# A change to a kernel

A Trainium2 kernel in Tile. Each change is traced through the code before it is run; then its result is given, and at the end why.

## The inputs

From the reference program:

~~~python
kernel_name = 'mk_adj_preln_d2_adj_512_d5d6c1'
def setup_inputs(seed: int = 0):
    np.random.seed(seed)
    _w = jnp.asarray
    def _rec_inputs():
        import jax
        import jax.numpy as jnp
        _gk = jax.random.key(seed)
        x = -0.0002928 + 1 * jax.random.normal(jax.random.fold_in(_gk, 1), (64, 256, 512), jnp.float32)
        _w = (1.0 + jnp.arange(256, dtype=jnp.float32)) ** -0.5
        _w = _w / _w.mean()
        _pij = jnp.clip(0.0625 * _w[:, None] * _w[None, :], 0.0, 1.0)
        _a = jax.random.uniform(jax.random.fold_in(_gk, 2), (256, 256)) < _pij
        _af = _a.astype(jnp.float32)
        adj = _af
        return x, adj
    x, adj = _rec_inputs()
    def _L0_gnn_setup():
        import jax, jax.numpy as jnp
        import numpy as np
        B, N, D, H = (4, 2048, 512, 8)
        HD = D // H
        key = jax.random.key(seed)
        ks = jax.random.split(key, 10)
        x = jax.random.normal(ks[0], (B, N, D), dtype=jnp.float32)
        adj = (jax.random.uniform(ks[1], (N, N)) < 0.1).astype(jnp.float32)
        s = 1.0 / np.sqrt(D)
        Wq = jax.random.normal(ks[2], (D, D), dtype=jnp.float32) * s
        Wk = jax.random.normal(ks[3], (D, D), dtype=jnp.float32) * s
        Wv = jax.random.normal(ks[4], (D, D), dtype=jnp.float32) * s
        Wo = jax.random.normal(ks[5], (D, D), dtype=jnp.float32) * s
        bq = jnp.zeros((D,), jnp.float32)
        bk = jnp.zeros((D,), jnp.float32)
        bv = jnp.zeros((D,), jnp.float32)
        bo = jnp.zeros((D,), jnp.float32)
        return {'x': x, 'adj': adj, 'Wq': Wq, 'bq': bq, 'Wk': Wk, 'bk': bk, 'Wv': Wv, 'bv': bv, 'Wo': Wo, 'bo': bo}
    _L0_gnn_all = _L0_gnn_setup()
    _L0_gnn_in = {k: v for k, v in _L0_gnn_all.items() if k in ('Wq', 'bq', 'Wk', 'bk', 'Wv', 'bv', 'Wo', 'bo', )}
    del _L0_gnn_all
    def _L1_gnn_setup():
        import jax, jax.numpy as jnp
        import numpy as np
        ALPHA = 0.2
        key = jax.random.key(seed)
        k0, k1, k2, k3 = jax.random.split(key, 4)
        B, N, C, F = (64, 1024, 512, 512)
        x = jax.random.normal(k0, (B, N, C), dtype=jnp.float32)
        W = jax.random.normal(k1, (C, F), dtype=jnp.float32) * (1.414 / np.sqrt(C + F))
        a = jax.random.normal(k2, (2 * F, 1), dtype=jnp.float32) * (1.414 / np.sqrt(2 * F + 1))
        beta = jnp.ones((1,), dtype=jnp.float32)
        mask = (jax.random.uniform(k3, (N, N)) < 0.3).astype(jnp.float32)
        return {'x': x, 'W': W, 'a': a, 'beta': beta, 'mask': mask}
    _L1_gnn_all = _L1_gnn_setup()
    _L1_gnn_in = {k: v for k, v in _L1_gnn_all.items() if k in ('W', 'a', 'beta', )}
    del _L1_gnn_all
    return {
        "x": x,
        "adj": adj,
        "L0_gnn_Wq": _L0_gnn_in["Wq"],
        "L0_gnn_bq": _L0_gnn_in["bq"],
        "L0_gnn_Wk": _L0_gnn_in["Wk"],
        "L0_gnn_bk": _L0_gnn_in["bk"],
        "L0_gnn_Wv": _L0_gnn_in["Wv"],
        "L0_gnn_bv": _L0_gnn_in["bv"],
        "L0_gnn_Wo": _L0_gnn_in["Wo"],
        "L0_gnn_bo": _L0_gnn_in["bo"],
        "L1_gnn_W": _L1_gnn_in["W"],
        "L1_gnn_a": _L1_gnn_in["a"],
        "L1_gnn_beta": _L1_gnn_in["beta"],
    }
~~~

## The kernel

This version passes the check below. Parts that the changes do not touch are left out, as marked.

~~~python
from contextlib import ExitStack
import concourse.bass as bass
import concourse.tile as tile
from concourse import mybir
from concourse.masks import make_identity
from concourse._compat import with_exitstack
F32 = mybir.dt.float32
I32 = mybir.dt.int32
AF = mybir.ActivationFunctionType
ALU = mybir.AluOpType
AX = mybir.AxisListType
ENG = mybir.EngineType
PSUM = bass.MemoryType.PSUM
P = 128
# ... lines 15 to 18 left out
def kernel_body(ctx: ExitStack, tc: tile.TileContext, x, adj, wq, bq, wk, bk, wv, bv, wo, bo, w, a, beta, out):
    nc = tc.nc
    B, N, D = x.shape
    H = 8
    HD = D // H
    HH = HD // 2
    NT = N // P
    DC = D // P
    QSCALE = 1.0 / 8.0
    NP = B // 2
    assert HD == 64 and N == 256 and D == 512 and B % 2 == 0 and NP > 4
    const = ctx.enter_context(tc.tile_pool(name="const", bufs=1))
# ... lines 31 to 37 stand in the diff
        return pools["ps"].tile([P, 512], F32, tag="ps", name=name, bufs=8)
    def two(ps):
        return ps.rearrange("p (j n) -> p j n", j=2)
    main = ExitStack()
    pools["sb"] = main.enter_context(tc.tile_pool(name="sb", bufs=1))
    pools["ps"] = main.enter_context(tc.tile_pool(name="ps", bufs=1, space=PSUM))
    XT, A, QK, V, PT, PP, OT, Y, H2, SC, ATT, ET = ({} for _ in range(12))
# ... lines 45 to 51 stand in the diff
    make_identity(nc, ident)
    ones = const.tile([P, P], F32, name="ones")
    nc.gpsimd.memset(ones, 1.0)
    mhalf = const.tile([P, 2 * NT], F32, name="mhalf")
    nc.gpsimd.memset(mhalf, -0.5)
    acc = const.tile([P, N], F32, name="acc")
    nc.gpsimd.memset(acc, 0.0)
    gsums = const.tile([P, B * NT], F32, name="gsums")
    def rows_in_order(src):
        return src.rearrange("(r c p) f -> r p c f", r=2, c=2)
    def wo_rows(src):
        return src.rearrange("(q i s d) f -> q i d s f", q=2, i=4, s=2, d=HH)
    def weight(name, src, permuted=False):
        raw = const.tile([P, 3, 2, N], F32, name=f"{name}_b")
        b12 = blk("set", f"{name}_b12")
        tt = const.tile([P, 4, 2, N], F32, name=f"{name}_t")
        def fetch(*which):
            for j in which:
                dst, r, f = ((raw[:, 0], 0, 0), (raw[:, 1], 1, 0), (b12, 0, 1), (raw[:, 2], 1, 1))[j]
                if permuted:
                    for i in range(4):
                        nc.sync.dma_start(dst[i * HH:(i + 1) * HH], wo_rows(src)[r, i, :, :, f * N:(f + 1) * N])
                else:
                    nc.sync.dma_start(dst, rows_in_order(src)[r, :, :, f * N:(f + 1) * N])
        b11, b21, b22 = (raw[:, i] for i in range(3))
        t1, t2, t3, t4 = (tt[:, i] for i in range(4))
        def sums():
# ... lines 79 to 82 left out
        return {1: b11, 2: b21, 3: b22, 4: t4, 5: t1, 6: t2, 7: t3}, b12, fetch, sums
    def column(name, src):
        t = const.tile([P, DC], F32, name=name)
        with nc.allow_non_contiguous_dma(reason="a bias, once"):
            nc.sync.dma_start(t, src.rearrange("(c p) -> p c", p=P))
        return t
    WQ, _, wq_fetch, wq_sums = weight("wq", wq)
    WK, _, wk_fetch, wk_sums = weight("wk", wk)
    wq_fetch(0)
    wk_fetch(0)
    load(0, 1)
# ... lines 94 to 100 left out
    WV, _, wv_fetch, wv_sums = weight("wv", wv)
    wv_fetch(*range(4))
    betai = const.tile([P, 3 * P], F32, name="betai")
    war = const.tile([P, 2, D], F32, name="war")
    maskT = const.tile([P, NT, N], F32, name="maskT")
    bo2 = const.tile([P, D], F32, name="bo2")
    def mask_rows():
        m = blk("e", "mask")
        nc.vector.tensor_scalar(m, adj_sb, -1.0, 1.0, ALU.mult, ALU.add)
        nc.scalar.activation(m, m, AF.Exp, scale=-1.0e9)
        return m
    def masks(m):
        ps = bank("maskt")
# ... lines 114 to 116 left out
        nc.vector.tensor_copy(maskT, ps)
    def along(ps, cols):
        for c, col in enumerate(cols):
            nc.tensor.transpose(ps[:, c * P:(c + 1) * P], col.to_broadcast([P, P]), ident)
    def project_b():
        WO, b12, fetch, sums = weight("wo", wo, True)
# ... lines 123 to 125 left out
        with nc.allow_non_contiguous_dma(reason="a bias, once"):
            bv_v = bv.rearrange("(q i s d) -> i d q s", q=2, i=4, s=2, d=HH)
# ... lines 128 to 137 left out
                        cbs.append(sb([P, 2, P], "rec", f"bvb_{c}"))
# ... lines 139 to 148 left out
    def project_a():
        blocks_w, b12, fetch, sums = weight("w", w)
        fetch(*range(4))
        sums()
# ... lines 153 to 157 left out
        for j in range(2):
            aj.append(sb([P, D], "y", f"a_{j}", BUFS["y"]))
            nc.sync.dma_start(aj[j], a[j * D:(j + 1) * D, 0].partition_broadcast(P))
        def part(n):
            if n < 4:
                j = n // 2
                for c in (2 * (n % 2), 2 * (n % 2) + 1):
                    for f in range(2):
                        b = ((WW[1], b12), (WW[2], WW[3]))[c // 2][f]
                        prod = sb([P, N], "rec", f"prod_{j}_{c}_{f}")
                        nc.vector.scalar_tensor_tensor(prod, b[:, c % 2, :], 1.0, aj[j][:, f * N:(f + 1) * N],
                                                       op0=ALU.mult, op1=ALU.mult, accum_out=wa[:, j, c, f:f + 1])
            elif n == 4:
                nc.vector.tensor_tensor(wa[:, :, :, 0], wa[:, :, :, 0], wa[:, :, :, 1], ALU.add)
                nc.gpsimd.memset(betai, 0.0)
                nc.vector.tensor_scalar(betai[:, P:2 * P], ident, bt, None, ALU.mult)
            else:
                for j in range(2):
                    ps = bank(f"pwa_{j}")
# ... lines 177 to 180 left out
    def stats(key, n, i, f, src):
        if key not in MV:
            MV[key] = (sb([P, n, 2, 6], f"st{n}", f"st_{key}"), sb([P, n, 2], f"mv{n}", f"mv_{key}"))
        nc.vector.bn_stats(MV[key][0][:, i, f, :], src)
    def scales(key, pieces):
        st, mv = MV.pop(key)
# ... lines 187 to 189 left out
        rstd = sb([P, n], f"rstd{n}", f"rstd_{key}")
        mr = sb([P, n], f"mr{n}", f"mr_{key}")
        nc.gpsimd.tensor_scalar(rstd, mv[:, :, 1], EPS, 1.0, ALU.add, ALU.mult)
        nc.gpsimd.tensor_tensor(rstd, rstd, mhalf[:, :n], ALU.pow)
        nc.gpsimd.tensor_tensor(mr, mv[:, :, 0], rstd, ALU.mult)
        return rstd, mr
    def minus(mr, key):
        n = mr.shape[1]
        nmr = sb([P, n], f"nmr{n}", f"nmr_{key}")
        nc.scalar.mul(nmr, mr, -1.0)
        return nmr
    class Unit:
        def __init__(self, name, mm):
            self.name, self.mm = name, mm
        def p(self, i):
            if i in (2, 3):
                self.mm(i, self.a if i == 2 else self.b, False)
                return
            ps = bank(f"{self.name}_p{i}")
            setattr(self, {1: "a", 4: "d", 5: "b", 6: "k", 7: "k"}[i], ps)
            self.mm(i, ps, True)
            if i == 1:
                self.u2 = blk("u", f"{self.name}_u2")
                nc.scalar.copy(self.u2, two(ps))
            if i == 6:
                nc.vector.tensor_tensor(self.u2, two(ps), self.u2, ALU.add)
            if i == 7:
                self.u3 = blk("u", f"{self.name}_u3")
                nc.vector.tensor_tensor(self.u3, two(ps), self.u2, ALU.add)
    def blocks(key, name):
        s = A[key] = {"name": name}
        return s
    def combine_31(s, a21, a22, tag="set"):
# ... lines 223 to 230 stand in the diff
    def combine_4(s):
        s[3] = blk(s["tag"], f"s4_{s['name']}")
        nc.vector.tensor_tensor(s[3], s[2], s[6], ALU.subtract)
    BLOCK = (1, 2, "a21", 4)
    def x_stats(p, i):
        stats(f"x{p}", 2 * NT, i, 0, XT[2 * p + i // NT, i % NT])
    def x_normal(p, sc, i):
        xt = XT[2 * p + i // NT, i % NT]
        nc.scalar.activation(xt, xt, AF.Identity, bias=sc[1][:, i:i + 1], scale=sc[0][:, i:i + 1])
    def x_t_graph(p, gi):
        s = A.get(("h", p)) or blocks(("h", p), f"h{p}")
        s["ps"] = []
        g = 2 * p + gi
        for half in range(2):
            ps = bank(f"tr_{g}_{half}")
            s["ps"].append(ps)
            for c in range(2):
                for t in range(NT):
                    f0 = (2 * half + c) * P
                    nc.tensor.transpose(ps[:, c * N + t * P:c * N + (t + 1) * P], XT[g, t][:, f0:f0 + P], ident)
            dst = s[BLOCK[2 * gi + half]] = blk("set", f"h_{g}_{half}")
            nc.scalar.activation(dst, two(ps), AF.Relu)
        for t in range(NT):
            XT.pop((g, t))
    def x_31(p):
        def relu_of(ps):
            return lambda dst, op, other: nc.vector.scalar_tensor_tensor(dst, two(ps), 0.0, other, op0=ALU.max, op1=op)
        combine_31(A["h", p], *map(relu_of, A["h", p]["ps"]))
    def x_t(p):
        x_t_graph(p, 0)
        x_t_graph(p, 1)
        x_31(p)
    class UnitQK(Unit):
        def __init__(self, p, ft):
            s = A["h", p]
            self.pair, self.ft = p, ft
            def mm(i, ps, start):
                for j, wj in enumerate((WQ, WK)):
                    for c in range(2):
                        nc.tensor.matmul(ps[:, j * N:(j + 1) * N], wj[i][:, c, ft * P:(ft + 1) * P], s[i][:, c, :],
                                         start=(start and j == 0 and c == 0), stop=(c == 1), skip_group_check=True)
            super().__init__(f"qk_{p}_{ft}", mm)
        def new(self, gi, fh):
            d = 2 * fh + self.ft
            dst = QK[2 * self.pair + gi, d] = blk("qk", f"qk_{2 * self.pair + gi}_{d}")
            return dst, (bq_sb[:, d:d + 1], bk_sb[:, d:d + 1])
        def put11(self):
            dst, bias = self.new(0, 0)
            for j in range(2):
                nc.scalar.activation(dst[:, j, :], self.a[:, j * N:(j + 1) * N], AF.Identity, bias=bias[j])
        def put(self, gi, fh, ps, u):
            dst, bias = self.new(gi, fh)
            for j in range(2):
                nc.vector.scalar_tensor_tensor(dst[:, j, :], ps[:, j * N:(j + 1) * N], bias[j], u[:, j, :],
                                               op0=ALU.add, op1=ALU.add)
        def put2(self):
            self.put(1, 1, self.b, self.u3)
            self.put(1, 0, self.d, self.u3)
        def put12(self):
            self.put(0, 1, self.b, self.u2)
# ... lines 291 to 297 left out
    class UnitV(Unit):
        def __init__(self, p):
            self.pair = p
            super().__init__(f"v_{p}", nodes_mm(A["h", p], WV))
        def new(self, gi, fh):
            dst = V[2 * self.pair + gi, fh] = blk("v", f"v_{2 * self.pair + gi}_{fh}")
            return dst
        def put11(self):
            nc.scalar.copy(self.new(0, 0), two(self.a))
        def put2(self):
            nc.vector.tensor_tensor(self.new(1, 1), two(self.b), self.u3, ALU.add)
# ... lines 309 to 331 stand in the diff
            for k in range(NT):
                for i in range(4):
                    c0 = i * HD + s * HH
# ... lines 335 to 351 stand in the diff
            s[i] = OT.pop((2 * p + gi, q))
        def of(src):
            return lambda dst, op, other: nc.gpsimd.tensor_tensor(dst, src, other, op)
        combine_31(s, of(s["a21"]), of(s[4]), tag)
    def residual(p, gi, fh, tag):
        g = 2 * p + gi
        r = Y[g, fh] = blk(tag, f"y_{g}_{fh}")
        nc.sync.dma_start(r, x[g].rearrange("(t p) c -> p t c", p=P)[:, :, fh * N:(fh + 1) * N])
        nc.gpsimd.tensor_tensor(r, r, bo2[:, fh * N:(fh + 1) * N].unsqueeze(1).to_broadcast([P, 2, N]), ALU.add)
    class UnitO(Unit):
        def __init__(self, p):
            self.pair = p
            super().__init__(f"o_{p}", nodes_mm(A["o", p], WO))
        def put11(self):
            y = Y[2 * self.pair, 0]
            nc.vector.tensor_tensor(y, two(self.a), y, ALU.add)
        def put(self, gi, fh, ps, u):
            y = Y[2 * self.pair + gi, fh]
            nc.vector.tensor_tensor(two(ps), two(ps), u, ALU.add)
            nc.vector.tensor_tensor(y, two(ps), y, ALU.add)
        def put2(self):
            y = Y[2 * self.pair + 1, 1]
            nc.vector.tensor_tensor(two(self.k), two(self.b), self.u3, ALU.add)
            nc.vector.tensor_tensor(y, two(self.k), y, ALU.add)
            self.put(1, 0, self.d, self.u3)
        def put12(self):
            self.put(0, 1, self.b, self.u2)
# ... lines 379 to 385 stand in the diff
            for f in range(2):
                nc.scalar.activation(h2[t][:, f * N:(f + 1) * N], Y[g, f][:, t, :], AF.Relu, bias=nmr[:, t:t + 1],
                                     scale=rstd[:, t:t + 1])
    def node_sums(g, t):
        for j in range(2):
            pr = sb([P, D], "c", f"pr_{g}_{t}_{j}", BUFS["c"])
            nc.vector.scalar_tensor_tensor(pr, H2[g][t], 1.0, war[:, j, :], op0=ALU.mult, op1=ALU.mult,
                                           accum_out=SC[g][:, t, j:j + 1])
    def gat_scores(g):
        sc = SC.pop(g)
        ps = bank(f"pe_{g}")
        along(ps, [sc[:, t, 1:2] for t in range(NT)])
        e = ATT[g] = blk("e", f"e_{g}")
        for t in range(NT):
            nc.vector.scalar_tensor_tensor(e[:, t, :], ps[:, :N], sc[:, t, 0:1], adj_sb[:, t, :], op0=ALU.add,
                                           op1=ALU.mult)
        nc.vector.scalar_tensor_tensor(e, e, ALPHA, e, op0=ALU.mult, op1=ALU.max)
    def gat_exp(g):
        for t in range(NT):
            i = NT * g + t
            nc.scalar.activation(ATT[g][:, t, :], ATT[g][:, t, :], AF.Exp, accum_out=gsums[:, i:i + 1])
    def gat_divide(e, sums, name):
        rec = sb([P, NT], "grec", f"grec_{name}", 3)
        nc.vector.reciprocal(rec, sums)
        for t in range(NT):
            nc.vector.scalar_tensor_tensor(e[:, t, :], e[:, t, :], rec[:, t:t + 1],
                                           betai[:, (1 - t) * P:(3 - t) * P], op0=ALU.mult, op1=ALU.add)
    def gat_t(g):
        e = ATT.pop(g)
        ET[g] = blk("eT", f"eT_{g}")
        ps = bank(f"at_{g}")
        for k in range(NT):
            for t in range(NT):
                nc.tensor.transpose(ps[:, k * N + t * P:k * N + (t + 1) * P], e[:, t, k * P:(k + 1) * P], ident)
        nc.scalar.copy(ET[g], two(ps))
    def z_graph(p, gi):
        s = A.get(("z", p)) or blocks(("z", p), f"z{p}")
        h2, eT = H2.pop(2 * p + gi), ET.pop(2 * p + gi)
        s["ps"] = []
        for half in range(2):
            ps = bank(f"pz_{p}_{gi}_{half}")
            s["ps"].append(ps)
            for f in range(2):
                fs = slice((2 * half + f) * P, (2 * half + f + 1) * P)
                for k in range(NT):
                    nc.tensor.matmul(ps[:, f * N:(f + 1) * N], h2[k][:, fs], eT[:, k, :],
                                     start=(k == 0), stop=(k == NT - 1))
            dst = s[BLOCK[2 * gi + half]] = blk("set", f"z_{p}_{gi}_{half}")
            nc.scalar.copy(dst, two(ps))
    def gat_z(p):
        z_graph(p, 0)
        z_graph(p, 1)
        z_31(p)
    def z_31(p):
        s = A["z", p]
        def of(ps):
# ... lines 442 to 462 stand in the diff
            self.elu(0, 0, two(self.a))
        def put2(self):
# ... lines 465 to 471 stand in the diff
            self.elu(1, 1, self.c, self.c, step)
            self.elu(1, 0, two(self.d), None, step)
        def put12(self):
            nc.vector.tensor_tensor(two(self.b), two(self.b), self.u2, ALU.add)
            self.elu(0, 1, two(self.b))
        def put12_finish(self):
            g = 2 * self.pair
            y = Y.pop((g, 1))
            v, m, o = (blk("v", f"{c}_{g}_1") for c in "vmo")
            for t in range(NT):
                nc.vector.tensor_tensor(v[:, t, :], self.b[:, t * N:(t + 1) * N], self.u2[:, t, :], ALU.add)
                nc.scalar.activation(m[:, t, :], v[:, t, :], AF.Exp)
            for t in range(NT):
                nc.vector.scalar_tensor_tensor(o[:, t, :], v[:, t, :], 0.0, y[:, t, :], op0=ALU.max, op1=ALU.add)
            for t in range(NT):
                nc.vector.scalar_tensor_tensor(o[:, t, :], m[:, t, :], 1.0, o[:, t, :], op0=ALU.min, op1=ALU.add)
                nc.sync.dma_start(out[g, t * P:(t + 1) * P, N:], o[:, t, :])
    def products(u, *which):
        for i in which:
            u.p(i)
            if i == 2:
                u.put11()
            if i == 5:
                u.put2()
            if i == 3:
                u.put12()
    SCALE = {}
    def x_scales(p):
        SCALE["x", p] = scales(f"x{p}", 1)
    def x_normals(p, *which):
        if 0 in which:
            rstd, mr = SCALE["x", p]
            SCALE["x", p] = rstd, minus(mr, f"x{p}")
        for i in which:
# ... lines 506 to 513 left out
    def y_scales(p):
        SCALE["y", p] = scales(f"y{p}", 2)
    def y_normal(p, gi):
        if gi == 1:
            rstd, mr = SCALE["y", p]
            SCALE["y", p] = rstd, minus(mr, f"y{p}")
        normal(2 * p + gi, *(c[:, NT * gi:NT * (gi + 1)] for c in SCALE["y", p]))
    def y_sums(p, gi, *which):
        for t in which:
            node_sums(2 * p + gi, t)
# ... lines 524 to 531 stand in the diff
        combine_4(s)
    flag = const.tile([1, 1], I32, name="flag")
    def in_range():
        bad = sb([P, 3], "bad", "bad", 1)
        for j, (src, op, bound) in enumerate(((acc, ALU.is_le, SAFE), (gsums, ALU.is_le, SAFE),
                                              (gsums, ALU.is_ge, 1.0 / SAFE))):
            ok = sb([P, N], "rec", f"ok_{j}")
            nc.vector.tensor_scalar(ok[:, :src.shape[-1]], src, bound, None, op)
            nc.vector.tensor_reduce(bad[:, j:j + 1], ok[:, :src.shape[-1]], AX.X, ALU.min)
        nc.vector.tensor_scalar(bad, bad, -1.0, 1.0, ALU.mult, ALU.add)
        return bad
    def count(bad):
        ps = bank("count")
        nc.tensor.matmul(ps[:1, :3], ones[:, :1], bad, start=True, stop=True)
# ... lines 546 to 548 left out
    def start():
        warm = bank("warm")
        for i in range(32):
            nc.tensor.transpose(warm[:, i % 4 * P:(i % 4 + 1) * P], ident, ident)
        def normals(g):
            for t in range(NT):
                stats(f"x0{g}", NT, t, 0, XT[g, t])
            rstd, mr = scales(f"x0{g}", 1)
            nmr = minus(mr, f"x0{g}")
            for t in range(NT):
                nc.scalar.activation(XT[g, t], XT[g, t], AF.Identity, bias=nmr[:, t:t + 1], scale=rstd[:, t:t + 1])
# ... lines 560 to 562 left out
        ua, ub, uv = UnitQK(0, 0), UnitQK(0, 1), UnitV(0)
        ua.p(1)
        wq_sums()
        ub.p(1)
# ... lines 567 to 569 left out
        combine_24(A["h", 0])
        load(1)
        wo_blocks, shift = project_b()
        products(ua, 2)
        products(ub, 2)
        m = mask_rows()
        products(ua, 4, 6)
        wv_sums()
        products(ua, 7, 5)
        products(ub, 4)
        products(ua, 3)
        for i in range(2 * NT):
            x_stats(1, i)
        x_scales(1)
        products(ub, 6)
        masks(m)
        products(ub, 7, 5)
# ... lines 587 to 671 stand in the diff
        x_normals(p + 1, 2, 3)
        uo.p(4)
# ... lines 674 to 773 stand in the diff
        uo.p(1)
        uo.p(4)
        y_sums(p - 1, 0, 0)
        combine_24(A["o", p])
        y_sums(p - 1, 0, 1)
        return uw, uo
    def end(uw, uo):
# ... lines 781 to 789 stand in the diff
        uw.finish(1, 0, nc.gpsimd)
        uw.finish(0, 1, nc.gpsimd)
        products(uo, 7)
        divide(p - 1)
        products(uo, 5)
        y_stats(g1, NT, 0, g1, 1)
        y_stats(g1, NT, 0, g1, 0)
# ... lines 797 to 817 stand in the diff
        gat_divide(ATT[g1], gsums[:, NT * g1:NT * g1 + NT], g1)
        uw.p(2)
        gat_scores(g0)
        gat_exp(g0)
        uw.p(7)
        gat_t(g1)
        uw.put11()
        uw.p(5)
        uw.put2_sums()
        combine_4(z)
# ... lines 828 to 836 stand in the diff
        uw.finish(0, 1, nc.gpsimd)
        bad = in_range()
        ps = A["z", p]["ps"]
        z_graph(p, 0)
# ... lines 841 to 847 stand in the diff
        uw.p(7)
        uw.p(5)
        uw.put2_sums()
        uw.p(2)
        uw.put2_elu()
        uw.put11()
        uw.finish(1, 1, nc.gpsimd)
        uw.finish(1, 0, nc.gpsimd)
        uw.finish(0, 0, nc.gpsimd)
        count(bad)
        uw.p(3)
        uw.put12_finish()
# ... lines 860 to 870 stand in the diff
        nmax = sb([P, NT], "gmax", f"gmax_{g}", 3)
        ssum = sb([P, NT], "gsum", f"gsum_{g}", 3)
        nc.vector.tensor_reduce(nmax, e, AX.X, ALU.max, negate=True)
        for t in range(NT):
            nc.scalar.activation(e[:, t, :], e[:, t, :], AF.Exp, bias=nmax[:, t:t + 1],
                                 accum_out=ssum[:, t:t + 1])
# ... lines 877 to 883 stand in the diff
            stats("fx", NT, t, 0, xt[:, t, :])
        rstd, mr = scales("fx", 1)
        nmr = minus(mr, "fx")
        for t in range(NT):
            nc.scalar.activation(xn[:, t, :], xt[:, t, :], AF.Identity, bias=nmr[:, t:t + 1], scale=rstd[:, t:t + 1])
        hT = sb([P, DC, N], "hT", "fhT", 1)
        for t in range(NT):
            ps = bank(f"ftr_{t}")
            for c in range(DC):
                nc.tensor.transpose(ps[:, c * P:(c + 1) * P], xn[:, t, c * P:(c + 1) * P], ident)
            nc.scalar.activation(hT[:, :, t * P:(t + 1) * P], ps.rearrange("p (c q) -> p c q", c=DC), AF.Relu)
        qk = []
        for j, bias in enumerate((bq_sb, bk_sb)):
            qk.append(sb([P, DC, N], f"qk{j}", f"fqk{j}", 1))
            for d in range(DC):
                ps = bank(f"fqk_{j}_{d}")
# ... lines 900 to 902 left out
                nc.scalar.activation(qk[j][:, d, :], ps[:, :N], AF.Identity, bias=bias[:, d:d + 1])
        v = sb([P, NT, D], "v", "fv", 1)
        for t in range(NT):
            ps = bank(f"fv_{t}")
# ... lines 907 to 910 left out
        for q in range(2):
            pts = []
            for i in range(4):
                hs = slice((i % 2) * HD, (i % 2 + 1) * HD)
                ps = bank(f"fsc_{q}_{i}")
                for t in range(NT):
                    nc.tensor.matmul(ps[:, t * N:(t + 1) * N], qk[0][hs, 2 * q + i // 2, t * P:(t + 1) * P],
                                     qk[1][hs, 2 * q + i // 2, :], start=True, stop=True)
                s = sb([P, NT, N], "s", f"fs_{q}_{i}", 2)
                nc.vector.scalar_tensor_tensor(s, two(ps), QSCALE, mask, op0=ALU.mult, op1=ALU.add)
                nmax = sb([P, NT], "nmax", f"fnmax_{q}_{i}", 2)
                ssum = sb([P, NT], "ssum", f"fssum_{q}_{i}", 2)
                nc.vector.tensor_reduce(nmax, s, AX.X, ALU.max, negate=True)
                for t in range(NT):
                    nc.scalar.activation(s[:, t, :], s[:, t, :], AF.Exp, bias=nmax[:, t:t + 1],
                                         accum_out=ssum[:, t:t + 1])
                nc.vector.reciprocal(ssum, ssum)
                nc.vector.tensor_tensor(s, s, ssum.unsqueeze(2).to_broadcast([P, NT, N]), ALU.mult)
                pts.append(sb([P, NT, N], "pt", f"fpt_{q}_{i}", 4))
                ps = bank(f"fat_{q}_{i}")
# ... lines 931 to 934 left out
                nc.vector.tensor_copy(pts[i], two(ps))
            ps = weigh(v[:, :, q * N:(q + 1) * N], pts, f"f{q}")
            nc.vector.tensor_copy(oT[:, 2 * q:2 * q + 2, :], two(ps))
        nc.gpsimd.tensor_tensor(xt, xt, bo2.unsqueeze(1).to_broadcast([P, NT, D]), ALU.add)
        for f in range(2):
            Y["f", f] = sb([P, NT, N], f"y{f}", f"fy{f}", 1)
            for t in range(NT):
                ps = bank(f"fo_{t}_{f}")
# ... lines 943 to 945 left out
                nc.vector.tensor_tensor(Y["f", f][:, t, :], ps[:, :N], xt[:, t, f * N:(f + 1) * N], ALU.add)
        for f in range(2):
            y_stats("f", NT, 0, "f", f)
        rstd, mr = scales("yf", 2)
        normal("f", rstd, minus(mr, "fy"))
# ... lines 951 to 953 left out
        gat_t("f")
        h2, eT = H2.pop("f"), ET.pop("f")
        zT = sb([P, DC, N], "zT", "fzT", 1)
        for f in range(DC):
            ps = bank(f"fz_{f}")
# ... lines 959 to 975 left out
    with tc.If(again > 0):
        with ExitStack() as st:
            pools["sb"] = st.enter_context(tc.tile_pool(name="fsb", bufs=1))
            pools["ps"] = st.enter_context(tc.tile_pool(name="fps", bufs=1, space=PSUM))
# ... lines 980 to 1018 left out
~~~

## The check

Each version is built for the chip and then run in the instruction-level simulator with its race detector on. The run must end, and the outputs must be finite and agree with the reference within bounds. A version can fail by a data race, a semaphore race, a deadlock, NaN or inf, wrong values, a read of memory that it has not written, or a refusal by the build. The simulator fills memory that was never written with NaN and refuses most reads of bytes that still belong to an earlier tile. Tile gives a tile its slot at its first write; tiles of one tag take their slots in the order in which the code first writes them, while other ready work may be reordered; a deadlock over slots is found when the kernel is built.

## Change 1, to the kernel above

~~~diff
--- before.py
+++ after.py
@@ -31,7 +31,7 @@
     pools = {}
     def sb(shape, tag, name, bufs=2):
         return pools["sb"].tile(shape, F32, tag=tag, name=name, bufs=bufs)
-    BUFS = {"set": 13, "qk": 8, "v": 4, "pt": 4, "xt": 4, "y": 8, "h2": 4, "e": 2, "eT": 2, "m": 2, "c": 3, "u": 4}
+    BUFS = {"set": 13, "qk": 8, "v": 4, "pt": 8, "x": 4, "y": 6, "e": 2, "eT": 2, "m": 2, "c": 3, "u": 4}
     def blk(tag, name):
         return sb([P, 2, N], tag, name, BUFS[tag])
     def bank(name):
@@ -45,7 +45,7 @@
     def load(p, *which):
         for g in [2 * p + gi for gi in which or (0, 1)]:
             for t in range(NT):
-                XT[g, t] = sb([P, D], "xt", f"x_{g}_{t}", BUFS["xt"])
+                XT[g, t] = sb([P, D], "x", f"x_{g}_{t}", BUFS["x"])
                 nc.sync.dma_start(XT[g, t], x[g, t * P:(t + 1) * P, :])
     load(0, 0)
     ident = const.tile([P, P], F32, name="ident")
@@ -223,8 +223,8 @@
         s["tag"] = tag
         s[7] = blk(tag, f"s3_{s['name']}")
         a21(s[7], ALU.subtract, s[1])
-        s[5] = blk(tag, f"s1_{s['name']}")
-        a22(s[5], ALU.add, s["a21"])
+        s[5] = s.pop("a21")
+        a22(s[5], ALU.add, s[5])
     def combine_2(s):
         s[6] = blk(s["tag"], f"s2_{s['name']}")
         nc.vector.tensor_tensor(s[6], s[5], s[1], ALU.subtract)
@@ -309,23 +309,24 @@
             nc.vector.tensor_tensor(self.new(1, 0), two(self.d), self.u3, ALU.add)
         def put12(self):
             nc.vector.tensor_tensor(self.new(0, 1), two(self.b), self.u2, ALU.add)
-    def scores(b, q, between=None):
-        pss = [bank(f"sc_{b}_{q}_{i}") for i in range(4)]
-        for pair in range(2):
-            qk = QK.pop((b, 2 * q + pair))
-            for k in range(NT):
-                for h in range(2):
-                    hs = slice(h * HD, (h + 1) * HD)
-                    nc.tensor.matmul(pss[2 * pair + h][:, k * N:(k + 1) * N], qk[hs, 1, k * P:(k + 1) * P],
-                                     qk[hs, 0, :], start=True, stop=True)
-        for i in range(4):
-            pt = PT[b, q, i] = blk("pt", f"pt_{b}_{q}_{i}")
-            nc.scalar.activation(pt, two(pss[i]), AF.Exp, scale=QSCALE)
-            nc.gpsimd.tensor_tensor(pt, pt, maskT, ALU.mult)
-            pp = PP[b, q, i] = sb([P, N], "pp", f"pp_{b}_{q}_{i}", 4)
-            nc.gpsimd.tensor_tensor(pp, pt[:, 0, :], pt[:, 1, :], ALU.add)
-            if between and i in between:
-                between[i]()
+    def scores(b, between={}):
+        for q in range(2):
+            pss = [bank(f"sc_{b}_{q}_{i}") for i in range(4)]
+            for pair in range(2):
+                qk = QK.pop((b, 2 * q + pair))
+                for k in range(NT):
+                    for h in range(2):
+                        hs = slice(h * HD, (h + 1) * HD)
+                        nc.tensor.matmul(pss[2 * pair + h][:, k * N:(k + 1) * N], qk[hs, 1, k * P:(k + 1) * P],
+                                         qk[hs, 0, :], start=True, stop=True)
+            for i in range(4):
+                pt = PT[b, q, i] = blk("pt", f"pt_{b}_{q}_{i}")
+                nc.scalar.activation(pt, two(pss[i]), AF.Exp, scale=QSCALE)
+                nc.gpsimd.tensor_tensor(pt, pt, maskT, ALU.mult)
+                pp = PP[b, q, i] = sb([P, N], "pp", f"pp_{b}_{q}_{i}", 8)
+                nc.gpsimd.tensor_tensor(pp, pt[:, 0, :], pt[:, 1, :], ALU.add)
+                if (q, i) in between:
+                    between[q, i]()
     def weigh(v, pts, name):
         ps = bank(f"av_{name}")
         for s in range(2):
@@ -335,17 +336,18 @@
                     nc.tensor.matmul(ps[i * HH:(i + 1) * HH, s * N:(s + 1) * N], v[:, k, c0:c0 + HH],
                                      pts[i][:, k, :], start=(k == 0), stop=(k == NT - 1))
         return ps
-    def values(b, q):
-        ps = weigh(V.pop((b, q)), [PT.pop((b, q, i)) for i in range(4)], f"{b}_{q}")
-        sums = bank(f"sm_{b}_{q}")
-        for i in range(4):
-            nc.tensor.matmul(sums[i * HH:(i + 1) * HH, :N], ones[:, :HH], PP.pop((b, q, i)), start=True, stop=True)
-        rec = sb([P, N], "rec", f"rec_{b}_{q}")
-        nc.vector.reciprocal(rec, sums[:, :N])
-        nc.vector.tensor_tensor(acc, sums[:, :N], acc, ALU.add)
-        OT[b, q] = blk("set", f"oT_{b}_{q}")
-        nc.vector.tensor_tensor(OT[b, q], two(ps), rec.unsqueeze(1).to_broadcast([P, 2, N]), ALU.mult)
-        return lambda: nc.gpsimd.tensor_tensor(acc, acc, rec, ALU.add)
+    def values(b):
+        for q in range(2):
+            ps = weigh(V.pop((b, q)), [PT.pop((b, q, i)) for i in range(4)], f"{b}_{q}")
+            sums = bank(f"sm_{b}_{q}")
+            for i in range(4):
+                nc.tensor.matmul(sums[i * HH:(i + 1) * HH, :N], ones[:, :HH], PP.pop((b, q, i)), start=True, stop=True)
+            rec = sb([P, N], "rec", f"rec_{b}_{q}")
+            nc.vector.reciprocal(rec, sums[:, :N])
+            nc.vector.tensor_tensor(acc, sums[:, :N], acc, ALU.add)
+            OT[b, q] = blk("set", f"oT_{b}_{q}")
+            nc.vector.tensor_tensor(OT[b, q], two(ps), rec.unsqueeze(1).to_broadcast([P, 2, N]), ALU.mult)
+            nc.vector.tensor_tensor(acc, acc, rec, ALU.add)
     def o_blocks(p, tag="set"):
         s = blocks(("o", p), f"o{p}")
         for i, (gi, q) in zip(BLOCK, ((0, 0), (0, 1), (1, 0), (1, 1))):
@@ -379,7 +381,7 @@
     def y_stats(key, n, i, g, fh):
         for t in range(NT):
             stats(f"y{key}", n, i + t, fh, Y[g, fh][:, t, :])
-    def normal(g, rstd, nmr, tag="h2"):
+    def normal(g, rstd, nmr, tag="x"):
         h2 = H2[g] = [sb([P, D], tag, f"h2_{g}_{t}", BUFS[tag]) for t in range(NT)]
         SC[g] = sb([P, NT, 2], "s12", f"s12_{g}", 3)
         for t in range(NT):
@@ -442,21 +444,23 @@
             return lambda dst, op, other: nc.vector.tensor_tensor(dst, two(ps), other, op)
         combine_31(s, *map(of, s["ps"]))
     class UnitW(Unit):
-        def __init__(self, p, tags=("m", "c")):
-            self.pair, self.o, self.tags = p, {}, tags
+        def __init__(self, p, tag=None):
+            self.pair, self.o, self.tag = p, {}, tag
             super().__init__(f"w_{p}", nodes_mm(A.pop(("z", p)), WW))
         def elu(self, gi, fh, src, o=None, step=None):
             g = 2 * self.pair + gi
             if not step:
-                m = blk(self.tags[0] if (gi, fh) != (0, 0) else "m", f"m_{g}_{fh}")
+                m = blk(self.tag or "m", f"m_{g}_{fh}")
                 nc.scalar.activation(m, src, AF.Relu, scale=-1.0)
                 nc.scalar.activation(m, m, AF.Exp, scale=-1.0)
-                self.o[gi, fh] = (o or blk(self.tags[1], f"o_{g}_{fh}"), m)
+                y = Y.pop((g, fh))
+                self.o[gi, fh] = (y if self.tag else o or blk("c", f"o_{g}_{fh}"), m, y)
             if step is not False:
-                nc.vector.scalar_tensor_tensor(self.o[gi, fh][0], src, 0.0, Y.pop((g, fh)), op0=ALU.max, op1=ALU.add)
+                o, m, y = self.o[gi, fh]
+                nc.vector.scalar_tensor_tensor(o, src, 0.0, y, op0=ALU.max, op1=ALU.add)
         def finish(self, gi, fh, eng):
             g = 2 * self.pair + gi
-            o, m = self.o[gi, fh]
+            o, m, _ = self.o[gi, fh]
             eng.tensor_tensor(o, o, m, ALU.add)
             nc.sync.dma_start(out[g].rearrange("(t p) c -> p t c", p=P)[:, :, fh * N:(fh + 1) * N], o)
         def put11(self):
@@ -465,7 +469,7 @@
             self.put2_sums()
             self.put2_elu()
         def put2_sums(self):
-            self.c = blk(self.tags[1], f"o_{2 * self.pair + 1}_1")
+            self.c = blk(self.tag or "c", f"o_{2 * self.pair + 1}_1")
             nc.vector.tensor_tensor(self.c, two(self.b), self.u3, ALU.add)
             nc.vector.tensor_tensor(two(self.d), two(self.d), self.u3, ALU.add)
         def put2_elu(self, step=None):
@@ -524,8 +528,8 @@
     def divide(p):
         for g in (2 * p + 1, 2 * p):
             gat_divide(ATT[g], gsums[:, NT * g:NT * (g + 1)], g)
-    def residuals(p, tag="y"):
-        for gi, fh in ((0, 0), (1, 1), (1, 0), (0, 1)):
+    def residuals(p, which, tag="y"):
+        for gi, fh in which:
             residual(p, gi, fh, tag)
     def combine_24(s):
         combine_2(s)
@@ -587,85 +591,80 @@
         x_normals(1, *range(2 * NT))
         uv.p(1)
         products(ub, 3)
-        scores(0, 0)
+        scores(0)
         shift(0)
         products(uv, 4, 6)
         shift(1)
         products(uv, 2, 7, 5)
         shift(2)
+        x_t(1)
+        load(2)
         products(uv, 3)
+        combine_24(A["h", 1])
         return wo_blocks
     def first():
-        add = values(0, 0)
-        scores(0, 1, {1: add})
-        x_t(1)
-        load(2)
-        s = A["h", 1]
-        ua, ub, uv = UnitQK(1, 0), UnitQK(1, 1), UnitV(1)
-        ua.p(1)
-        combine_24(s)
-        products(ua, 4, 6)
+        values(0)
+        scores(1)
+        residuals(0, ((0, 0), (1, 1), (1, 0), (0, 1)))
+        ua, ub = UnitQK(1, 0), UnitQK(1, 1)
+        products(ua, 1, 4, 6)
         prods = project_a()
         prods(0)
-        products(ua, 2, 7)
-        add = values(0, 1)
-        scores(1, 0, {1: add})
-        residuals(0)
-        products(ua, 5)
+        products(ua, 2, 7, 5)
         ub.p(1)
         prods(1)
-        products(ub, 4)
         products(ua, 3)
-        products(ub, 6)
+        products(ub, 4, 6)
         prods(2)
-        products(ub, 2)
-        add = values(1, 0)
-        scores(1, 1, {1: add})
         products(ub, 7, 5)
-        uv.p(1)
-        products(ub, 3)
         prods(3)
+        products(ub, 2, 3)
         prods(4)
-        products(uv, 4)
+        values(1)
+        scores(2)
+        o_blocks(0)
+        uv = UnitV(1)
+        products(uv, 1, 4)
         for i in range(2 * NT):
             x_stats(2, i)
-        add = values(1, 1)
         x_scales(2)
-        scores(2, 0, {1: add})
-        o_blocks(0)
-        products(uv, 6, 2)
+        products(uv, 6, 2, 7, 5)
         x_normals(2, *range(2 * NT))
-        products(uv, 7, 5)
         prods(5)
+        uo = UnitO(0)
+        uo.p(1)
         products(uv, 3)
         combine_24(A["o", 0])
-        uo = UnitO(0)
-        uo.p(1)
-        uo.p(4)
-        add = values(2, 0)
-        scores(2, 1, {1: add})
-        products(uo, 6, 2)
+        products(uo, 4, 6, 2, 7)
         return uo
     def first_half(p):
-        g0, g1 = 2 * p, 2 * p + 1
+        uv = UnitV(p)
+        products(uv, 1, 4)
+        gat_t(2 * p - 3)
+        gat_t(2 * p - 4)
+        products(uv, 6, 2, 7, 5)
+        gat_z(p - 2)
+        load(p + 1)
+        residuals(p - 1, ((0, 0), (1, 1)))
+        products(uv, 3)
+        combine_24(A["z", p - 2])
         uw = UnitW(p - 2)
-        uw.p(1)
+        products(uw, 1, 4, 6)
         x_stats(p + 1, 0)
         x_stats(p + 1, 1)
-        uw.p(4)
+        products(uw, 2, 7)
         x_stats(p + 1, 2)
         x_stats(p + 1, 3)
-        products(uw, 6, 2, 7, 5)
+        products(uw, 5)
         uw.finish(0, 0, nc.gpsimd)
         o_blocks(p - 1)
         x_scales(p + 1)
-        add = values(g0, 0)
-        scores(g0, 1, {1: add})
+        residuals(p - 1, ((1, 0), (0, 1)))
+        uo = UnitO(p - 1)
+        uo.p(1)
         uw.p(3)
         combine_2(A["o", p - 1])
         x_normals(p + 1, 0, 1)
-        uo = UnitO(p - 1)
-        uo.p(1)
         uw.finish(1, 1, nc.vector)
         uw.put12()
         uw.finish(1, 0, nc.vector)
@@ -674,100 +673,81 @@
         combine_4(A["o", p - 1])
         uo.p(6)
         uw.finish(0, 1, nc.vector)
-        products(uo, 2)
+        products(uo, 2, 7)
         return uo
     def second_half(p, uo):
         g0, g1 = 2 * p, 2 * p + 1
-        products(uo, 7)
         y_stats_0(p - 1)
         products(uo, 5)
         x_t(p + 1)
-        if p + 2 < NP:
-            load(p + 2)
         products(uo, 3)
-        combine_2(A["h", p + 1])
-        add = values(g0, 1)
+        values(g0)
+        combine_24(A["h", p + 1])
         y_stats_1(p - 1)
         y_stats_2(p - 1)
-        combine_4(A["h", p + 1])
-        scores(g1, 0, {1: lambda: (add(), y_scales(p - 1))})
+        scores(g1, {(0, 2): lambda: y_scales(p - 1)})
         ua, ub = UnitQK(p + 1, 0), UnitQK(p + 1, 1)
-        products(ua, 1, 4)
+        products(ua, 1, 4, 6)
         y_normal(p - 1, 1)
-        products(ua, 6)
+        products(ua, 2)
         y_sums(p - 1, 1, 0, 1)
-        products(ua, 2)
         y_normal(p - 1, 0)
         products(ua, 7, 5)
         y_sums(p - 1, 0, 0)
-        add = values(g1, 0)
-        scores(g1, 1, {1: add})
+        ub.p(1)
         products(ua, 3)
         y_sums(p - 1, 0, 1)
-        products(ub, 1, 4, 6)
+        products(ub, 4, 6)
         gat_scores(g1 - 2)
-        products(ub, 2)
         gat_exp(g1 - 2)
+        ub.p(7)
         gat_scores(g0 - 2)
         gat_exp(g0 - 2)
-        products(ub, 7)
+        products(ub, 5)
         divide(p - 1)
-        products(ub, 5)
-        add = values(g1, 1)
-        scores(g1 + 1, 0, {1: add})
-        if p == NP - 2:
-            o_blocks(p, "xt")
-        residuals(p)
-        uv = UnitV(p + 1)
-        uv.p(1)
-        gat_t(g1 - 2)
-        gat_t(g0 - 2)
-        products(ub, 3)
-        products(uv, 4, 6, 2, 7, 5)
-        if p == NP - 2:
-            return uv
-        gat_z(p - 1)
-        products(uv, 3)
-        combine_24(A["z", p - 1])
-    def last(uv):
+        products(ub, 2, 3)
+        values(g1)
+        scores(g1 + 1)
+    def last():
         p = NP - 1
         g0, g1 = 2 * p, 2 * p + 1
+        uv = UnitV(p)
+        products(uv, 1, 4)
+        gat_t(g1 - 4)
+        gat_t(g0 - 4)
+        products(uv, 6, 2, 7, 5)
+        gat_z(p - 2)
+        products(uv, 3)
+        o_blocks(p - 1, "x")
+        residuals(p - 1, ((0, 0), (1, 1), (1, 0), (0, 1)), "qk")
+        combine_24(A["z", p - 2])
+        values(g0)
+        scores(g1)
         combine_24(A["o", p - 1])
-        add = values(g0, 0)
-        scores(g0, 1, {1: add})
-        products(uv, 3)
         uo = UnitO(p - 1)
         products(uo, 1, 4, 6, 2, 7)
         y_stats_0(p - 1)
-        add = values(g0, 1)
-        scores(g1, 0, {1: add})
         products(uo, 5)
         y_stats_1(p - 1)
-        gat_z(p - 2)
+        uw = UnitW(p - 2, "set")
+        uw.p(1)
         products(uo, 3)
         y_stats_2(p - 1)
         y_scales(p - 1)
-        combine_24(A["z", p - 2])
-        add = values(g1, 0)
-        scores(g1, 1, {0: lambda: y_normal(p - 1, 1), 1: add})
-        uw = UnitW(p - 2, ("pt", "xt"))
-        products(uw, 1, 4)
+        residuals(p, ((0, 0), (1, 1), (1, 0), (0, 1)), "qk")
+        products(uw, 4)
+        y_normal(p - 1, 1)
+        products(uw, 6)
         y_sums(p - 1, 1, 0, 1)
-        products(uw, 6)
         y_normal(p - 1, 0)
         products(uw, 2, 7)
         uw.finish(0, 0, nc.gpsimd)
-        residual(p, 0, 0, "qk")
+        uw.p(5)
+        uw.put2_sums()
+        values(g1)
+        o_blocks(p)
         gat_scores(g1 - 2)
         gat_exp(g1 - 2)
-        uw.p(5)
-        uw.put2_sums()
-        add = values(g1, 1)
-        o_blocks(p)
-        residual(p, 1, 1, "qk")
-        residual(p, 1, 0, "qk")
-        residual(p, 0, 1, "qk")
-        add()
         uw.put2_elu(False)
         uw.p(3)
         uo = UnitO(p)
@@ -781,9 +761,9 @@
         p = NP - 1
         g0, g1 = 2 * p, 2 * p + 1
         products(uo, 2)
+        uo.p(6)
         gat_scores(g0 - 2)
         gat_exp(g0 - 2)
-        uo.p(6)
         uw.put2_elu(True)
         uw.put12()
         uw.finish(1, 1, nc.gpsimd)
@@ -797,21 +777,21 @@
         rstd, mr = scales(f"y{g1}", 2)
         gat_t(g1 - 2)
         gat_t(g0 - 2)
-        normal(g1, rstd, minus(mr, f"y{g1}"), "qk")
+        normal(g1, rstd, minus(mr, f"y{g1}"), "v")
         y_stats(g0, NT, 0, g0, 0)
         products(uo, 3)
         y_stats(g0, NT, 0, g0, 1)
         rstd, mr = scales(f"y{g0}", 2)
         z_graph(p - 1, 0)
         z_graph(p - 1, 1)
-        normal(g0, rstd, minus(mr, f"y{g0}"), "qk")
+        normal(g0, rstd, minus(mr, f"y{g0}"), "v")
         y_sums(p, 1, 0, 1)
         gat_scores(g1)
         z_31(p - 1)
         gat_exp(g1)
         z = A["z", p - 1]
         combine_2(z)
-        uw = UnitW(p - 1, ("pt", "xt"))
+        uw = UnitW(p - 1, "pt")
         products(uw, 1, 4)
         y_sums(p, 0, 0, 1)
         products(uw, 6)
@@ -828,9 +808,9 @@
         uw.finish(0, 0, nc.gpsimd)
         z_graph(p, 1)
         gat_divide(ATT[g0], gsums[:, NT * g0:NT * g0 + NT], g0)
-        uw.put2_elu()
         uw.p(3)
         gat_t(g0)
+        uw.put2_elu()
         uw.put12()
         uw.finish(1, 1, nc.gpsimd)
         uw.finish(1, 0, nc.gpsimd)
@@ -841,7 +821,7 @@
         A["z", p]["ps"] = ps
         z_31(p)
         combine_24(A["z", p])
-        uw = UnitW(p, ("pt", "xt"))
+        uw = UnitW(p, "pt")
         uw.p(1)
         uw.p(4)
         uw.p(6)
@@ -860,11 +840,10 @@
     with tc.manual_schedule(engines={ENG.PE, ENG.DVE, ENG.Activation, ENG.Pool}):
         WO = start()
         WW = {}
-        uo = first()
-        second_half(1, uo)
+        second_half(1, first())
         for p in range(2, NP - 1):
-            uv = second_half(p, first_half(p))
-        end(*last(uv))
+            second_half(p, first_half(p))
+        end(*last())
     def shifted_scores(g):
         gat_scores(g)
         e = ATT[g]
@@ -877,7 +856,7 @@
         gat_divide(e, ssum, g)
     main.close()
     def general(src, dst, W, mask):
-        xt = sb([P, NT, D], "x", "fx", 1)
+        xt = sb([P, NT, D], "fx", "fx", 1)
         nc.sync.dma_start(xt, src)
         xn = sb([P, NT, D], "xn", "fxn", 1)
         for t in range(NT):
~~~

### Trace

1. Hunks in order.
 - `BUFS`: "pt" 4→8, "xt" and "h2" (4+4) become "x" 4, "y" 8→6.
 - `load`: XT tiles take tag "x".
 - `combine_31`: `s[5]` reuses the "a21" tile in place, one "set" tile fewer.
 - `scores(b)` and `values(b)` cover both q; "pp" 4→8; the `acc += rec` add moves from gpsimd to vector.
 - `normal`: default tag "x".
 - `UnitW`: one `tag`; with a tag, the output tile is the Y tile and m, c come from that tag.
 - `residuals(p, which, tag)`.
 - `start`, `first`, `first_half`, `second_half`, `last`: reordered, with UnitV moved to the next half.
 - `end`: H2 of the last pair in "v", UnitW in "pt", small moves. Driver calls are adapted.
 - `general`: xt tag renamed "fx".

2. Space. A block is 2*256*4 = 2048 bytes per partition. pt +8192, xt/h2 to x −8192, y −4096, pp +4*1024 = +4096. The net is 0. In the fallback pool, xt leaves tag "x", which the [P,512] h2 tiles now take.

3. Is the in-place sum in `combine_31` right? `a21(s[7], ALU.subtract, s[1])` is issued first. Then `s[5] = s.pop("a21")` and `a22(s[5], ALU.add, s[5])` give a22 + a21 elementwise. For x and z the a21 argument reads PSUM `ps`. For o, `of(s["a21"])` captures the tile before the pop, and `s[7]` reads it before the overwrite. In the o case both run on gpsimd over the same partitions, and Tile orders the WAR. `combine_2` later reads `s[5]`, which it needs as a sum. Values hold.

4. Data order of attention.
 - Start: `scores(0)` after both QK units of pair 0.
 - `first`: `values(0)` (V of pair 0 finished by `products(uv, 3)`), `scores(1)`, the units of pair 1, `values(1)`, `scores(2)`.
 - `second_half(1)`: `values(2)` with V from `uv` in `first`, then `scores(3)`, ua/ub of pair 2, `values(3)`, `scores(4)`.
 - `first_half(2)` makes V of pair 2, and `second_half(2)` starts with `values(4)`.
 - Last, NP = 32: `second_half(30)` ends in `scores(62)`; `last` makes V(31), then `values(62)`, `scores(63)`, `values(63)`.
 
 Every pop has its key.

5. Tags "pt", "pp", "qk", "v". One `scores` takes 8 pt and 8 pp tiles. The preceding `values` has all its reads earlier on PE, so 8 slots suffice. QK of a pair is 8 tiles; `scores(g1)` precedes `ua`, so all are free. The next UnitV follows `values(g1)`, so "v" 4 holds.

6. Tag "x", 4 slots. Could XT and H2 block each other? `load(2)` in `start` follows `x_t(1)`. In `second_half(p)`, `x_t(p + 1)` makes the last reads of XT before `y_normal(p - 1, 1)` takes two slots and `y_normal(p - 1, 0)` two. H2 is last read in `gat_z(p - 1)`, at `first_half(p+1)`, immediately before `load(p + 2)` in absolute numbering. In `last`, `gat_z(29)` frees 4, `o_blocks(30, "x")` takes 1 and `combine_24` 2. Products 1,4,6,2,7,5,3 of that UnitO all precede `y_normal(30, 1)`. No cycle.

7. Tag "y", 6 slots. `first`: 4 residuals plus `aj` 2 = 6. `first_half(2)`: Y(0) is 4, plus residuals (0,0),(1,1) = 6. The other two come after `products(uw, 5)`, where the vector ops of `put11` and `put2` have read Y (0,0), (1,1), (1,0). The fourth is read by `put12`. The next call again finds 4 held. In `last` residuals use "qk": `scores(62)` freed 4 for pair 30, and `scores(63)` freed 4 before `residuals(31)`. Exactly 8, and h2 no longer asks for "qk".

8. Tag "set", 13 slots.
 - `start`: when `x_t(1)` comes, h0 has only block 3 unread; 1+5, plus at most weight blocks.
 - `first`: h1 7 + OT 4 + s7 = 12; `combine_24` of o comes after `products(uv, 3)`.
 - `first_half`: h 7 + OT 4 = 11. After uv's six products, 5 remain, `gat_z` adds 5 = 10, block 3 leaves and `combine_24` adds 2 = 11. `o_blocks` makes at most 12, falling as uw proceeds. 
 - `second_half`: h 7 + OT 4 = 11.
 - `last`: OT(30) 4 + z 7 = 11, `values(62)` makes 13, exactly full. The next "set" tile is `m` of uw at `products(uw, 2, 7)`, after UnitO(30) has read its four. Later: OT(31) 4, s7, c, m(1,1), m(1,0) = 8, o's two = 10, m(0,1) = 11.
 
 The tight place fits.

9. `UnitW`. With a tag, `o` is Y and `scalar_tensor_tensor(o, src, 0.0, y, ...)` works in place; `m` was derived from `src`, so nothing is lost. For (1,1), `src` is `self.c`, separately held. With `put2_elu(False)` then `(True)`, the triple keeps y after the pop. Without a tag, m needs a third slot at (1,0) while "m" has 2. It is freed by `uw.finish(0, 0, nc.gpsimd)`, later in code but on Pool. Does Pool wait for Activation there? Its inputs are m and o of (0,0), made earlier, and its earlier queue entries are two residuals whose y slots are free (step 7). No cycle. The fourth m follows `uw.finish(1, 1, nc.vector)`.

10. PSUM, 8 banks. `scores(0)` runs with uv.a held: the q=1 banks wait only for Exp reads of q=0, which need nothing later from PE. `gat_z` in `first_half`: uv.b plus 4. `values(63)`: uw.d, uw.b plus 4. `end` with `put2_elu` after `gat_t(g0)`: d, b, at, two pz held = 5, and `z_graph(p, 0)` brings 7. `uo.p(6)` before `gat_scores`: uw.d, b, uo a, d, k, one = 6. All fit. No two groups gain a shared bank, since every tile is a whole bank.

11. "u" 4: among the overlaps are uv u2 with uo u2 in `first` and uw u2 with uo(31) u2 near the end; `products(uo, 7)` comes after `uw.put12()`. "e"/"eT": `gat_t(2p-3)`, `gat_t(2p-4)` match the preceding `divide`; `gat_z` frees eT. Small tags of `scales` have 2 slots, and in the loop x and y uses alternate.

12. `end`: h2 of 63 and 62 take four "v" slots after `values(63)`. `put12_finish` wants three "v" after both `z_graph(31, ·)`. "pt": 5 tiles for pair 30, then 4 for 31; the ninth waits on `uw.finish(0, 0)` of the earlier unit, already issued. `acc` is now updated only on vector after its memset, and Tile supplies its waits.

13. Left-out lines (the rest of `start`, `y_stats_*`) could still use a removed key or hold a tile, but nothing printed shows it. The riskiest point is the full "set" pool at `values(62)`, closed by UnitO(30) reading its four blocks before uw's first `m`. The second is Y/qk at exactly 8, closed by `scores(63)` preceding `residuals(31)`. No fault was found; the forecast is a pass.

Verdict before the run: it passes the check (chance of passing: 82 in 100).

### Result

The version passed the check. It also gave the right result on a Trainium2 chip.

## Why change 1 passed

A near version deadlocked:

~~~text
DeadlockException: Deadlock detected!
Tile s2_o30_22347 (needed by I-22348, InstTensorTensor from kernel.py::229) is waiting for a slot of tag 'set' of pool 'sb' (bufs=13); all of that tag's slots are held by oT_60_0_21725, oT_60_1_21753, oT_61_0_22022, oT_62_0_22252, oT_62_1_22280, s2_z29_22223, s3_o30_22208, s3_z29_22199, s4_z29_22225, z_29_0_0_22176, z_29_0_1_22183, z_29_1_0_22190, z_29_1_1_22197.
If the tiles on a line above must be live at the same time, raise bufs= for their tag or give some of them another tag.
  line 992, in kernel: with _tile.TileContext(nc) as tc:
~~~

From that version to this one:

~~~diff
--- before.py
+++ after.py
@@ -220,14 +220,15 @@
         s = A[key] = {"name": name}
         return s
-    def combine_31(s, a21, a22):
-        s[7] = blk("set", f"s3_{s['name']}")
+    def combine_31(s, a21, a22, tag="set"):
+        s["tag"] = tag
+        s[7] = blk(tag, f"s3_{s['name']}")
         a21(s[7], ALU.subtract, s[1])
         s[5] = s.pop("a21")
         a22(s[5], ALU.add, s[5])
     def combine_2(s):
-        s[6] = blk("set", f"s2_{s['name']}")
+        s[6] = blk(s["tag"], f"s2_{s['name']}")
         nc.vector.tensor_tensor(s[6], s[5], s[1], ALU.subtract)
     def combine_4(s):
-        s[3] = blk("set", f"s4_{s['name']}")
+        s[3] = blk(s["tag"], f"s4_{s['name']}")
         nc.vector.tensor_tensor(s[3], s[2], s[6], ALU.subtract)
     BLOCK = (1, 2, "a21", 4)
@@ -348,5 +349,5 @@
             nc.vector.tensor_tensor(OT[b, q], two(ps), rec.unsqueeze(1).to_broadcast([P, 2, N]), ALU.mult)
             nc.vector.tensor_tensor(acc, acc, rec, ALU.add)
-    def o_blocks(p):
+    def o_blocks(p, tag="set"):
         s = blocks(("o", p), f"o{p}")
         for i, (gi, q) in zip(BLOCK, ((0, 0), (0, 1), (1, 0), (1, 1))):
@@ -354,5 +355,5 @@
         def of(src):
             return lambda dst, op, other: nc.gpsimd.tensor_tensor(dst, src, other, op)
-        combine_31(s, of(s["a21"]), of(s[4]))
+        combine_31(s, of(s["a21"]), of(s[4]), tag)
     def residual(p, gi, fh, tag):
         g = 2 * p + gi
@@ -718,5 +719,5 @@
         gat_z(p - 2)
         products(uv, 3)
-        o_blocks(p - 1)
+        o_blocks(p - 1, "x")
         residuals(p - 1, ((0, 0), (1, 1), (1, 0), (0, 1)), "qk")
         combine_24(A["z", p - 2])
~~~

The tightest place is tag "set" (13 slots) in `last`. When `values(g0)` runs for graph 62, four oT tiles of pair 30 and seven z_29 tiles are live, 11 in all. Its two oT tiles make 13. It fits because `o_blocks(p - 1, "x")` puts s3_o30 in tag "x", and `s["tag"]` sends s2_o30 and s4_o30 there too. `gat_z(p - 2)` has just freed that tag's four slots. The three tiles have their last reads in `products(uo, 1, 4, 6, 2, 7)`, then 5 and 3, all before `y_normal(p - 1, 1)` asks for two "x" slots.

The near version kept those three in "set". Its message lists 13 holders: five oT tiles, s3_o30 and the seven z_29 tiles. oT_61_1 is absent, likely because product 4 of UnitO(30) had already read it. s2_o30 then needs a fourteenth slot. The z_29 slots come free only through UnitW(29), whose products stand in the code behind UnitO(30)'s products 6, 2, 7 and 5. Those need s2_o30 or follow a product that does. The deciding rule is the message's: a tile waits while every slot of its tag is held. The build found it, so no program reached a chip. The version with "x" also gave the right result on a chip.

The trace in hindsight. The forecast was right. Step 8 decided it, with "OT(30) 4 + z 7 = 11, `values(62)` makes 13, exactly full"; the message's holders agree with that account once s3_o30 is moved out and oT_61_1 is put back. Step 6 supplied the other half: 1 plus 2 tiles in "x", gone before `y_normal(30, 1)`. One count in step 8 is false: "OT(31) 4, s7, c, m(1,1), m(1,0) = 8". At `uw.put2_elu(False)` block 3 of z29 is still unread, since `uw.p(3)` follows, so it is 9; still under 13. Step 13 rested on left-out lines: the rest of `start` and `y_stats_*`. The pass settles those doubts for the build and this run.

To carry over. When a reordering lets two sets of blocks live together in one tag, count every live tile at the next first write, including the derived sums still to be made. If one set is moved to another tag, check that its last reads precede that tag's next user.
